# A change to a kernel

A Trainium2 kernel in raw Bass. Each change is traced through the code before it is run; then its result is given, and at the end why.

## The kernel

This version passes the check below. Parts that the changes do not touch are left out, as marked.

~~~python
from contextlib import ExitStack
import concourse.bass as bass
from concourse import mybir
P = 128
F32 = mybir.dt.float32
I32 = mybir.dt.int32
ALU = mybir.AluOpType
ACT = mybir.ActivationFunctionType
AX_X = mybir.AxisListType.X
GROUP = 4
GROUPS = 4
RING = GROUP * GROUPS
MIN_SLOTS = 20
TOP = 8
END_PARTS = ((0, 2), (2, 1), (3, 1))
OWN_SLOTS = 5
DICE_EPS = 0.001
BN_EPS = 1e-05
CHUNK = 256
FILLERS = (10, 5)
def recommender_kernel(nc, items, users, history, item_table, user_table, W1, b1, g1, be1, a1,
                       W2, b2, g2, be2, a2, W3, b3, out):
    B, HIST = history.shape
    N_ITEM, D = item_table.shape
    N_USER = user_table.shape[0]
    D_IN, D1 = W1.shape
    D2 = W2.shape[1]
    TILES = B // P
    KX, M1, M2 = D_IN // P, D1 // P, D2 // P
    spans = [(0, P), (P, P)] + [(b, CHUNK) for b in range(CHUNK, B, CHUNK)]
    N_SPANS = len(spans)
    NARROW = 2
    DIRECT = 4
    QUARTER = 4 * P
    Z_DVE = 2
    FIRST = 2 * P
    EARLY = 8
    LOW, HIGH = HIST // 2, HIST - MIN_SLOTS
    BINS = HIGH - LOW + 1
    LAST, LAST_ITEM = N_USER - 1, N_ITEM - 1
    SLOTS = TILES * HIST
    COLS = SLOTS + HIST + 2 * RING
    PAIRS = SLOTS // GROUP + TILES + 1
    assert D == P and D_IN == 3 * P and B % CHUNK == 0 and TILES * P == B
    assert CHUNK == 2 * P and N_USER % 2 == 0 and BINS * TILES <= 512 and 2 * TILES * TILES <= 512
    with ExitStack() as ctx:
        def sb(name, shape, dt=F32):
            return ctx.enter_context(nc.sbuf_tensor(name, shape, dt))
        def sem(name):
            return ctx.enter_context(nc.semaphore(name))
        h1 = sb("h1", [P, M1, B])
        w1 = sb("w1", [P, KX, D1])
        w2 = sb("w2", [P, M1, D2])
        wide = sb("wide", [P, 4 * B])
        work = sb("work", [P, 3 * M1 * CHUNK])
        WHOSE, OUT = HIST, HIST + 2
        ROW = HIST + 4
        people = wide[:, 0:TILES * ROW].rearrange("p (t x) -> p t x", x=ROW)
        at = TILES * ROW
        own_rows = [wide[:, at + i * TILES * D:at + (i + 1) * TILES * D].rearrange("p (s d) -> p s d", d=D) for i in range(2)]
        at += 2 * TILES * D
        slot_no = wide[:, at:at + COLS]
        at += COLS
        own_places = [room.rearrange("p (s b) -> p s b", b=P)
                      for room in (wide[:, at:at + OWN_SLOTS * P], work[:, 3 * M1 * CHUNK - OWN_SLOTS * P:3 * M1 * CHUNK])]
        assert at + OWN_SLOTS * P <= 4 * B
        n_idx = TILES * HIST
        assert 2 * M1 == TILES
        places = h1[:, :, B - 2 * P:B].rearrange("p m (j b) -> p m j b", b=P)
        assert n_idx <= B - 2 * P
        hist_raw = h1[:, 0, 0:n_idx].bitcast(I32)
        hist_fix = h1[:, 1, 0:n_idx]
        is_last = h1[:, 2, 0:n_idx]
        hist_low = h1[:, 3, 0:n_idx]
        bin_ranks = h1[:, 4, 0:BINS * TILES]
        slot_part = h1[:, 5, 0:TILES * TILES]
        reached = h1[:, 6, 0:BINS * TILES]
        stream = work[:, 0:COLS].bitcast(I32)
        raw = work[:, COLS:COLS + GROUP * PAIRS]
        score = work[:, COLS + GROUP * PAIRS:COLS + 2 * GROUP * PAIRS]
        assert COLS + 2 * GROUP * PAIRS <= 3 * M1 * CHUNK
        h2 = wide[:, 0:M2 * B].rearrange("p (m b) -> p m b", m=M2)
        dev = [work[:, i * M1 * CHUNK:(i + 1) * M1 * CHUNK] for i in range(3)]
        gate = h1.rearrange("p m b -> p (m b)")[:, 0:TILES * D2].rearrange("p (t f) -> p t f", f=D2)
        zw = h1.rearrange("p m b -> p (m b)")[:, TILES * D2:2 * TILES * D2].rearrange("p (m b) -> p m b", m=M2)
        assert 2 * TILES * D2 <= M1 * B
        back = w1.rearrange("p k n -> p (k n)")[:, 4 * CHUNK:4 * CHUNK + TILES * P].rearrange("p (t b) -> p t b", b=P)
        assert 4 * CHUNK + TILES * P <= KX * D1
        col_tree = w1.rearrange("p k n -> p (k n)")[:, 0:4 * CHUNK]
        ids_raw = sb("ids_raw", [P, 2 * TILES], I32)
        ids_fix = sb("ids_fix", [P, 2 * TILES])
        ids_far = sb("ids_far", [P, 2 * TILES])
        ids_upto = sb("ids_upto", [P, 2 * TILES])
        goes_on = sb("goes_on", [P, 2 * TILES])
        own_sum = sb("own_sum", [P, 2 * TILES])
        own_idx = sb("own_idx", [P, 2 * TILES], I32)
        next_row = sb("next_row", [P, 2, D])
        next_idx = sb("next_idx", [P, 2], I32)
        lasts_row = sb("lasts_row", [P, TILES])
        rank_row = sb("rank_row", [P, TILES])
        rank_sb = sb("rank_sb", [P, TILES])
        more_places = [sb(f"more_places{i}", [P, P]) for i in range(2)]
        own_rank = sb("own_rank", [P, 2, TILES])
        most_f = sb("most_f", [1, 2])
        more = sb("more", [1, 2], I32)
        half_no = sb("half_no", [P, 1])
        last_no = sb("last_no", [P, 1])
        bin_no = sb("bin_no", [P, BINS])
        col_no = sb("col_no", [P, P])
        tile_floor = sb("tile_floor", [P, TILES])
        not_after = sb("not_after", [P, TILES, TILES])
        not_before = sb("not_before", [P, P])
        bin_rows = sb("bin_rows", [P, BINS])
        bin_ends = sb("bin_ends", [P, BINS])
        bin_base = sb("bin_base", [P, BINS])
        whose = sb("whose", [P, TILES, 2])
        fewest = sb("fewest", [P, TILES])
        fewest_no = sb("fewest_no", [P, TILES])
        left = sb("left", [P, TILES])
        slots = sb("slots", [P, TILES])
        tile_slots = sb("tile_slots", [P, TILES], I32)
        ends_f = sb("ends_f", [P, TILES + 1])
        ends = sb("ends", [P, TILES + 1], I32)
        top = sb("top", [P, TOP])
        slot_idx = sb("slot_idx", [P, RING], I32)
        rows = sb("rows", [P, RING, D])
        dev_sq = rows.rearrange("p j d -> p (j d)")
        assert RING * D >= M1 * CHUNK
        prod = sb("prod", [P, GROUP, D])
        scaled = sb("scaled", [P, GROUP, D])
        ranked = sb("ranked", [P, 2, ROW])
        own = sb("own", [P, 2, D])
        last_row = sb("last_row", [P, D])
        last_item = sb("last_item", [P, D])
        last_prod = sb("last_prod", [P, D])
        last_score = sb("last_score", [P, 1])
        last_weight = sb("last_weight", [P, 1])
        last_scaled = sb("last_scaled", [P, D])
        both_T = sb("both_T", [P, 2 * P])
        pooled_T = sb("pooled_T", [P, P])
        ident = sb("ident", [P, P])
        mean_of1 = sb("mean_of1", [P, P])
        ones = sb("ones", [P, P])
        n_par = 3 * M1 + 4 * M2
        par_rows = sb("par_rows", [n_par, P])
        par = sb("par", [P, n_par])
        alphas = sb("alphas", [P, 2])
        rest = sb("rest", [P, 2])
        over = sb("over", [P, 2])
        bias3 = sb("bias3", [P, 1])
        stats1 = sb("stats1", [P, M1, TILES, 6])
        stats2 = sb("stats2", [P, M2, N_SPANS - 1, 6])
        mv = sb("mv", [P, M1, 2])
        mv_end = sb("mv_end", [P, M1, 2])
        bn_v = sb("bn_v", [P, M1])
        bn_s = sb("bn_s", [P, M1])
        bn_r = sb("bn_r", [P, M1])
        bn_m = sb("bn_m", [P, M1])
        scale1 = sb("scale1", [P, M1])
        shift1 = sb("shift1", [P, M1])
        scale2 = sb("scale2", [P, M2])
        shift2 = sb("shift2", [P, M2])
        col_sum = sb("col_sum", [P, CHUNK])
        sq_sum = sb("sq_sum", [P, CHUNK])
        var_eps = sb("var_eps", [P, 1])
        root = [sb(f"root{i}", [P, CHUNK]) for i in range(2)]
        stats3 = sb("stats3", [P, TILES, 6])
        mv3 = sb("mv3", [P, TILES, 2])
        var2 = sb("var2", [P, TILES])
        root2 = sb("root2", [P, TILES])
        inv2 = sb("inv2", [P, TILES])
        guess = sb("guess", [P, TILES - EARLY])
        minus_arg = sb("minus_arg", [P, TILES])
        y_sum = sb("y_sum", [P, TILES])
        root_dry = sb("root_dry", [P, 1])
        at_place = sb("at_place", [P, TILES, TILES])
        y_placed = sb("y_placed", [P, TILES, TILES])
        y_out = sb("y_out", [P, TILES])
        b1c, g1c, be1c = (par[:, i * M1:(i + 1) * M1] for i in range(3))
        b2c, g2c, be2c, w3c = (par[:, 3 * M1 + i * M2:3 * M1 + (i + 1) * M2] for i in range(4))
        ps = ctx.enter_context(nc.psum_tensor("ps", [P, 8, 512], F32))
        most_ps = ps[0:1, 0, 0:2 * P].rearrange("p (i b) -> p i b", b=P)
        bins_ps = ps[:, 2, 0:BINS]
        before_ps = ps[:, 2, 64:64 + BINS]
        ids_neg = ps[:, 1, 0:2 * TILES]
        ids_slot = ps[:, 1, 32:32 + 2 * TILES]
        ids_in = ps[:, 1, 64:64 + 2 * TILES]
        lasts = ps[:, 1, 96:96 + TILES]
        lasts_cut = ps[:, 1, 112:112 + TILES]
        rank = ps[:, 0, 2 * P:2 * P + TILES]
        rank_bins = ps[:, 1, 144:144 + TILES]
        same = ps[:, 1, 256:512].rearrange("p (t u) -> p t u", u=TILES)
        own_slots = [ps[:, 3, i * TILES * TILES:(i + 1) * TILES * TILES].rearrange("p (s t) -> p s t", t=TILES) for i in range(2)]
        hist_sign = [ps[:, 4 + 2 * i:6 + 2 * i, :].rearrange("p a f -> p (a f)")[:, 0:n_idx // 2] for i in range(2)]
        in_bin = ps[:, 4, 0:BINS * TILES].rearrange("p (c t) -> p c t", t=TILES)
        rows_ps = ps[:, 6, 0:ROW]
        own_ps = ps[:, 7, 0:2 * D]
        filler_ps = ps[:, 7, 3 * P:4 * P]
        par_ps = ps[:, 2, 256:256 + n_par]
        pooled_ps = ps[:, 1, 0:P]
        l1_ps = ps[:, 2:4, :].rearrange("p a (m b) -> p (a m) b", b=P)
        user_now = ps[:, 4, 0:D]
        turn_ps = ps[:, 5, 0:2 * P]
        l2_ps = [ps[:, 2 * i:2 * i + 2, :].rearrange("p a (m b) -> p (a m) b", b=CHUNK) for i in range(2)]
        idle_ps = ps[:, 0, 0:P]
        avg_ps = [ps[:, 4 + 3 * i, 0:CHUNK] for i in range(2)]
        inv_ps = [ps[:, 5, i * CHUNK:(i + 1) * CHUNK] for i in range(2)]
        var_ps = ps[:, 6, 0:CHUNK]
        counted_ps = [ps[:, i, :] for i in range(3)]
        turned_ps = [ps[:, 3 + i, :] for i in range(2)]
        y_ps = ps[:, 0, 0:TILES]
        weighted_ps = [ps[:, 5 + i, :] for i in range(3)]
        ids_loaded = sem("ids_loaded")
        hist_loaded = [sem(f"hist_loaded{i}") for i in range(2)]
        par_loaded = sem("par_loaded")
        alphas_loaded = sem("alphas_loaded")
        last_loaded = sem("last_loaded")
        w1_loaded = sem("w1_loaded")
        w2_loaded = sem("w2_loaded")
        consts_made = sem("consts_made")
        prep = sem("prep")
        slots_counted = sem("slots_counted")
        most_turned = sem("most_turned")
        most_ready = sem("most_ready")
        own_found = sem("own_found")
        next_found = [sem(f"next_found{i}") for i in range(2)]
        own_moved = [sem(f"own_moved{i}") for i in range(2)]
        own_landed = [sem(f"own_landed{i}") for i in range(2)]
        own_ranked = sem("own_ranked")
        dried = sem("dried")
        signs_made = sem("signs_made")
        hist_fixed = sem("hist_fixed")
        keys_low = sem("keys_low")
        keys_fixed = sem("keys_fixed")
        flags_set = sem("flags_set")
        bins_counted = sem("bins_counted")
        bins_summed = sem("bins_summed")
        places_found = sem("places_found")
        more_found = [sem(f"more_found{i}") for i in range(2)]
        more_used = [sem(f"more_used{i}") for i in range(2)]
        own_places_found = [sem(f"own_places_found{i}") for i in range(2)]
        whose_kept = sem("whose_kept")
        plan_ready = sem("plan_ready")
        par_turned = sem("par_turned")
        par_ready = sem("par_ready")
        own_placed = [sem(f"own_placed{i}") for i in range(2)]
        rows_placed = sem("rows_placed")
        tile_kept = sem("tile_kept")
        slot_no_made = sem("slot_no_made")
        turned = sem("turned")
        both_kept = sem("both_kept")
        top_found = sem("top_found")
        keys_cut = sem("keys_cut")
        sorted_out = sem("sorted_out")
        idx_ready = sem("idx_ready")
        landed = [sem(f"landed{j}") for j in range(RING)]
        arrived = sem("arrived")
        stream_over = sem("stream_over")
        user_set = sem("user_set")
        item_set = sem("item_set")
        user_kept = sem("user_kept")
        last_dotted = sem("last_dotted")
        last_weighed = sem("last_weighed")
        last_ready = sem("last_ready")
        multiplied = sem("multiplied")
        dotted = sem("dotted")
        scored = sem("scored")
        slot_scaled = sem("slot_scaled")
        rows_free = sem("rows_free")
        end_scaled = sem("end_scaled")
        end_multiplied = sem("end_multiplied")
        end_dotted = sem("end_dotted")
        end_scored = sem("end_scored")
        pair_summed = sem("pair_summed")
        pooled = sem("pooled")
        pooled_kept = sem("pooled_kept")
        l1_done = sem("l1_done")
        l1_kept = sem("l1_kept")
        stats_done = sem("stats_done")
        passed = sem("passed")
        aggregated = [sem(f"aggregated{n}") for n in (1, 2)]
        bn_rooted = [sem(f"bn_rooted{n}") for n in (1, 2)]
        bn_step = [sem(f"bn_step{n}") for n in (1, 2)]
        bn_ready = [sem(f"bn_ready{n}") for n in (1, 2)]
        normed_act = sem("normed_act")
        normed_other = sem("normed_other")
        normed_first = sem("normed_first")
        col_step = sem("col_step")
        col_summed = sem("col_summed")
        avg_ready = sem("avg_ready")
        dev_ready = sem("dev_ready")
        squared = sem("squared")
        sq_step = sem("sq_step")
        sq_summed = sem("sq_summed")
        var_ready = sem("var_ready")
        rooted = sem("rooted")
        inverted = sem("inverted")
        arg_ready = sem("arg_ready")
        gated = sem("gated")
        dice_done = sem("dice_done")
        l2_done = sem("l2_done")
        l2_kept = sem("l2_kept")
        l2_stats_done = sem("l2_stats_done")
        z_normed = sem("z_normed")
        z_first = sem("z_first")
        z_turned = sem("z_turned")
        z_weighted = sem("z_weighted")
        z_for_count = sem("z_for_count")
        z_counted = sem("z_counted")
        zw_pool = sem("zw_pool")
        guessed = sem("guessed")
        var2_ready = sem("var2_ready")
        rooted2 = sem("rooted2")
        inv2_step = sem("inv2_step")
        arg2_ready = sem("arg2_ready")
        gated2 = sem("gated2")
        y_summed = sem("y_summed")
        backs_made = sem("backs_made")
        y_moved = sem("y_moved")
        y_home = sem("y_home")
        y_kept = sem("y_kept")
        stored = sem("stored")
        N_CONSTS = 16
        N_FIRST, N_IDENT = 3, 5
        def hold(eng, semaphore, value):
            if not isinstance(value, int):
                eng.wait_ge(semaphore, value)
                eng.sem_inc(passed, 1)
            elif value > 0:
                eng.wait_ge(semaphore, value)
        def end_of(eng, t):
            return eng.value_load(ends[0:1, t + 1:t + 2], min_val=MIN_SLOTS * (t + 1), max_val=HIST * (t + 1))
        def more_of(eng, i):
            return eng.value_load(more[0:1, i:i + 1], min_val=1, max_val=TILES - OWN_SLOTS)
        def chunk(c):
            return slice(spans[c][0], spans[c][0] + spans[c][1])
        def tiles_of(c):
            return range(spans[c][0] // P, (spans[c][0] + spans[c][1]) // P)
        def dev_of(c):
            return dev[c % 3][:, 0:M1 * spans[c][1]]
        def by_block(flat, m):
            return flat.rearrange("p (m b) -> p m b", m=m)
        def stats_of(c):
            return () if c == 0 else (0, slice(0, CHUNK)) if c == 1 else (c - 1, chunk(c))
        def by_other(c):
            return range(3, M1) if c == 0 else range(0, M1) if c in (2, 4) else range(5, M1) if c == 3 else range(M1 - 2, M1)
        def others(c):
            return sum(len(by_other(x)) for x in range(1, c + 1))
        block = ctx.enter_context(nc.Block())
        @block.sync
# ... lines 351 to 373 left out
        def _(pool):
# ... lines 375 to 385 left out
            nc.gpsimd.memset(ones[:, :], 1.0).then_inc(consts_made, 1)
            nc.gpsimd.iota(bin_no[:, :], [[1, BINS]], base=LOW, channel_multiplier=0,
                           allow_small_or_imprecise_dtypes=True).then_inc(consts_made, 1)
            nc.gpsimd.memset(not_before[:, :], -1.0).then_inc(consts_made, 1)
# ... lines 390 to 405 left out
            def gather_own(i, of, idx):
                nc.gpsimd.indirect_dma_start(of, None, (user_table, item_table)[i],
                                             bass.IndirectOffsetOnAxis(idx, 0)).then_inc(own_landed[i], 16)
# ... lines 409 to 413 left out
            for i in range(2):
                with pool.Fori(0, more_of(pool, i)) as s:
                    hold(pool, own_moved[i], s + 1)
                    nc.gpsimd.tensor_copy(next_idx[:, i:i + 1], own_idx[:, bass.ds(s + (i * TILES + OWN_SLOTS), 1)]).then_inc(next_found[i], 1)
                    hold(pool, next_found[i], s + 1)
                    gather_own(i, next_row[:, i, :], next_idx[:, i:i + 1])
            def gather(q, j):
                s = q * GROUP + j
                nc.gpsimd.indirect_dma_start(rows[:, s, :], None, user_table,
                                             bass.IndirectOffsetOnAxis(slot_idx[:, s:s + 1], 0)).then_inc(landed[s], 16)
            def relay(q, count):
                for j in range(GROUP):
                    pool.wait_ge(landed[q * GROUP + j], count)
                    pool.sem_inc(arrived, 1)
# ... lines 428 to 435 left out
            assert RING == 16
            with pool.Fori(1, rings) as r:
                for q in range(GROUPS):
                    hold(pool, idx_ready, GROUPS * r + (q + 1))
# ... lines 440 to 450 left out
            def normalise(c):
                for k in by_other(c):
                    nc.gpsimd.tensor_scalar(h1[:, k, chunk(c)], h1[:, k, chunk(c)], scale1[:, k:k + 1],
                                            shift1[:, k:k + 1], ALU.mult, ALU.add).then_inc(normed_other, 1)
# ... lines 455 to 477 left out
        def _(dve):
# ... lines 479 to 497 left out
            def find_own(i, c, n, at):
                square = [P, TILES, TILES]
                nc.vector.tensor_tensor(own_slots[i], ids_slot[:, c].unsqueeze(1).to_broadcast(square),
                                        col_no[:, 0:TILES].unsqueeze(2).to_broadcast(square), ALU.is_equal).then_inc(prep, 1)
                dve.wait_ge(prep, at + 1)
                by_slot = slot_part.rearrange("p (s t) -> p s t", t=TILES)
                nc.vector.tensor_tensor(by_slot, own_slots[i], ids_fix[:, c].unsqueeze(1).to_broadcast(square), ALU.mult).then_inc(prep, 1)
                dve.wait_ge(prep, at + 2)
                nc.vector.tensor_reduce(own_sum[:, c], by_slot, AX_X, ALU.add).then_inc(prep, 1)
                dve.wait_ge(prep, at + 3)
                nc.vector.tensor_copy(own_idx[:, c], own_sum[:, c]).then_inc(own_found, 1)
# ... lines 509 to 529 left out
            dve.wait_ge(prep, 20)
            nc.vector.tensor_tensor(in_bin, lasts_cut.unsqueeze(1).to_broadcast([P, BINS, TILES]),
                                    bin_no[:, :].unsqueeze(2).to_broadcast([P, BINS, TILES]), ALU.is_equal).then_inc(prep, 1)
            dve.wait_ge(prep, 21)
            nc.vector.tensor_reduce(bin_rows[:, :], in_bin, AX_X, ALU.add).then_inc(bins_counted, 1)
# ... lines 535 to 542 left out
            dve.wait_ge(bins_summed, 2)
            nc.vector.tensor_tensor_scan(bin_ends[:, :], ones[:, 0:BINS], bins_ps, 0.0, ALU.mult, ALU.add).then_inc(prep, 1)
            dve.wait_ge(prep, 26)
            nc.vector.tensor_tensor(bin_base[:, :], bin_ends[:, :], before_ps, ALU.add).then_inc(prep, 1)
            dve.wait_ge(prep, 27)
            ranks3 = bin_ranks.rearrange("p (t c) -> p t c", c=BINS)
            nc.vector.tensor_tensor(ranks3, in_bin.rearrange("p c t -> p t c"),
                                    bin_base[:, :].unsqueeze(1).to_broadcast([P, TILES, BINS]), ALU.mult).then_inc(prep, 1)
            dve.wait_ge(prep, 28)
            nc.vector.tensor_reduce(rank_bins, ranks3, AX_X, ALU.add).then_inc(prep, 1)
            dve.wait_ge(prep, 29)
            nc.vector.tensor_tensor(rank, rank_bins, rank_row[:, :], ALU.add).then_inc(prep, 1)
            dve.wait_ge(prep, 30)
            def find_places(t, j):
                shape = [P, M1, P]
                nc.vector.scalar_tensor_tensor(places[:, :, j, :],
                                               rank.rearrange("p (m j) -> p m j", j=2)[:, :, j].unsqueeze(2).to_broadcast(shape),
                                               -float(t * P), col_no[:, 0:P].unsqueeze(1).to_broadcast(shape),
                                               ALU.add, ALU.is_equal).then_inc(places_found, 1)
            def find_own_places(i, t):
                shape = [P, OWN_SLOTS, P]
                nc.vector.scalar_tensor_tensor(own_places[i], own_rank[:, i, 0:OWN_SLOTS].unsqueeze(2).to_broadcast(shape),
                                               -float(t * P), col_no[:, 0:P].unsqueeze(1).to_broadcast(shape),
                                               ALU.add, ALU.is_equal).then_inc(own_places_found[i], 1)
                with dve.Fori(0, own_more[i]) as s:
                    hold(dve, more_used[i], own_more[i] * t + s + 1)
                    nc.vector.scalar_tensor_tensor(more_places[i][:, :], own_rank[:, i, bass.ds(s + OWN_SLOTS, 1)].to_broadcast([P, P]),
                                                   -float(t * P), col_no[:, 0:P],
                                                   ALU.add, ALU.is_equal).then_inc(more_found[i], 1)
# ... lines 572 to 581 left out
            def find_top(t, before):
                hold(dve, keys_cut, before)
                nc.vector.max(top[:, :], ranked[:, t % 2, 0:HIST]).then_inc(top_found, 1)
            def hand_top(col, before):
                hold(dve, top_found, before + 1)
                nc.vector.tensor_scalar(stream[:, bass.ds(col, TOP)], top[:, :], -1.0, float(LAST), ALU.mult, ALU.add).then_inc(sorted_out, 1)
            def cut_top(t, before):
                hold(dve, sorted_out, before + 1)
                of = ranked[:, t % 2, 0:HIST]
                nc.vector.match_replace(of, top[:, :], of, 0.0).then_inc(keys_cut, 1)
# ... lines 592 to 604 left out
            dve.wait_ge(prep, 33)
            by_tile = reached.rearrange("p (t c) -> p t c", c=BINS)
            nc.vector.tensor_tensor(by_tile, bin_ends[:, :].unsqueeze(1).to_broadcast([P, TILES, BINS]),
                                    tile_floor[:, :].unsqueeze(2).to_broadcast([P, TILES, BINS]), ALU.is_le).then_inc(prep, 1)
            dve.wait_ge(prep, 34)
            nc.vector.tensor_reduce(fewest[:, :], by_tile, AX_X, ALU.add).then_inc(prep, 1)
# ... lines 611 to 622 left out
            def slots_of(t):
                return dve.value_load(tile_slots[0:1, t:t + 1], min_val=MIN_SLOTS, max_val=HIST)
            def rounds_of(slots):
                return (slots + (TOP - 1)) >> 3
            begin = [0, slots_of(0)]
            first_rounds = rounds_of(begin[1])
            with dve.Fori(RING // TOP, first_rounds) as r:
                find_top(0, r)
                hand_top(r * TOP, r)
# ... lines 632 to 647 left out
            def layer1_stats(t):
                dve.wait_ge(l1_kept, M1 * (t + 1))
                for m in range(M1):
                    nc.vector.bn_stats(stats1[:, m, t, :], h1[:, m, t * P:(t + 1) * P]).then_inc(stats_done, 1)
# ... lines 652 to 672 left out
            def weigh_end(g, t, bound):
                for i, (j, n) in enumerate(END_PARTS):
                    hold(dve, arrived, g * GROUP + (j + n))
                    part = bass.ds(g * GROUP + (t * GROUP + j), n)
                    nc.vector.tensor_tensor(prod[:, j:j + n, :], rows[:, bass.ds((g & (GROUPS - 1)) * GROUP + j, n), :],
                                            user_now.unsqueeze(1).to_broadcast([P, n, D]), ALU.mult).then_inc(end_multiplied, 1)
                    dve.wait_ge(end_multiplied, i + 1)
                    nc.vector.tensor_reduce(raw[:, part], prod[:, j:j + n, :], AX_X, ALU.add).then_inc(end_dotted, 1)
                    dve.wait_ge(end_dotted, i + 1)
                    nc.vector.scalar_tensor_tensor(score[:, part], slot_no[:, bass.ds(g * GROUP + j, n)], bound, raw[:, part],
                                                   ALU.is_lt, ALU.mult).then_inc(end_scored, 1)
            sorted_before = [first_rounds]
            for t in range(TILES):
# ... lines 686 to 718 left out
                def group(r):
                    if isinstance(r, int) and not t:
                        return r
                    return (dve.snap(r + g0) if t else r).with_bounds(max_val=HIST * (t + 1) // GROUP - 1)
                from_begin = ends_f[:, t:t + 1]
                if last:
# ... lines 725 to 733 left out
                    nc.vector.tensor_tensor(means, means, b1c.unsqueeze(2).to_broadcast([P, M1, 2]), ALU.subtract).then_inc(bn_step[0], 1)
                    with dve.Fori(GROUPS, g1 - g0) as r:
                        weigh(group(r), t, ALU.is_ge, from_begin, True)
                else:
# ... lines 738 to 742 left out
                    if t == 0:
                        take_parameters()
                    with dve.Fori(2, rounds) as r:
                        weigh(group(r), t, ALU.is_ge, from_begin, True, r)
                    with dve.Fori(rounds, g1 - g0) as r:
                        weigh(group(r), t, ALU.is_ge, from_begin, True)
                if t + 2 < TILES:
# ... lines 750 to 789 left out
            def center(c):
                w = spans[c][1]
                dve.wait_ge(avg_ready, c + 1)
                if c >= 3:
                    dve.wait_ge(dice_done, 2 * (c - 2))
                nc.vector.tensor_tensor(by_block(dev_of(c), M1), h1[:, :, chunk(c)],
                                        avg_ps[c % 2][:, 0:w].unsqueeze(1).to_broadcast([P, M1, w]),
                                        ALU.subtract).then_inc(dev_ready, 1)
# ... lines 798 to 826 left out
            def invert(c):
                w = spans[c][1]
                dve.wait_ge(rooted, c + 1)
                nc.vector.reciprocal(inv_ps[c % 2][:, 0:w], root[c % 2][:, 0:w]).then_inc(inverted, 1)
            def scale(c):
                w = spans[c][1]
                dve.wait_ge(inverted, c + 1)
                nc.vector.tensor_tensor(by_block(dev_of(c), M1), by_block(dev_of(c), M1),
                                        inv_ps[c % 2][:, 0:w].unsqueeze(1).to_broadcast([P, M1, w]),
                                        ALU.mult).then_inc(arg_ready, 1)
            def mix(c):
                dve.wait_ge(gated, c + 1)
                if c == 0:
                    dve.wait_ge(par_ready, 6)
                for half in (slice(0, 4), slice(4, M1)):
                    nc.vector.scalar_tensor_tensor(h1[:, half, chunk(c)], by_block(dev_of(c), M1)[:, half, :], over[:, 0:1],
                                                   h1[:, half, chunk(c)], ALU.add, ALU.mult).then_inc(dice_done, 1)
            def count_chunk(c):
                at, users_at = stats_of(c)
                dve.wait_ge(l2_kept, M2 * (c + 1))
                for k in range(M2):
                    nc.vector.bn_stats(stats2[:, k, at, :], h2[:, k, users_at]).then_inc(l2_stats_done, 1)
# ... lines 849 to 901 left out
            def count(t):
                dve.wait_ge(z_for_count, t + 1)
                nc.vector.bn_stats(stats3[:, t, :], counted_ps[t % 3]).then_inc(z_counted, 1)
            def aggregate(t):
                dve.wait_ge(z_counted, t + 1)
                nc.vector.bn_aggr(mv3[:, t, :], stats3[:, t, :]).then_inc(bn_step[1], 1)
            def spread(of):
                dve.wait_ge(bn_step[1], M2 + 3 + of.stop)
                nc.vector.tensor_scalar(var2[:, of], mv3[:, of, 1], float(D2), D2 * DICE_EPS,
                                        ALU.mult, ALU.add).then_inc(var2_ready, 1)
            def make_args(of, before):
                dve.wait_ge(inv2_step, before)
                nc.vector.scalar_tensor_tensor(minus_arg[:, of], mv3[:, of, 0], -1.0, inv2[:, of],
                                               ALU.mult, ALU.mult).then_inc(arg2_ready, 1)
            def invert_root(of):
                y, v, x = inv2[:, of], var2[:, of], guess[:, :]
                dve.wait_ge(var2_ready, 2)
                nc.vector.tensor_scalar(y.bitcast(I32), v.bitcast(I32), -0.5, float(0x5f3759df), ALU.mult, ALU.add).then_inc(guessed, 1)
                for i in range(3):
                    dve.wait_ge(guessed, 3 * i + 1)
                    nc.vector.tensor_tensor(x, y, y, ALU.mult).then_inc(guessed, 1)
                    dve.wait_ge(guessed, 3 * i + 2)
                    nc.vector.scalar_tensor_tensor(x, x, -0.5, v, ALU.mult, ALU.mult).then_inc(guessed, 1)
                    dve.wait_ge(guessed, 3 * i + 3)
                    nc.vector.scalar_tensor_tensor(y, x, 1.5, y, ALU.add, ALU.mult).then_inc(guessed if i < 2 else inv2_step, 1)
            def sum_up(t):
                dve.wait_ge(gated2, t + 1)
                dve.wait_ge(z_weighted, t + 1)
                nc.vector.scalar_tensor_tensor(gate[:, t, :], gate[:, t, :], over[:, 1:2], weighted_ps[t % 3],
                                               ALU.add, ALU.mult, accum_out=y_sum[:, t:t + 1]).then_inc(y_summed, 1)
# ... lines 932 to 954 left out
        def _(act):
# ... lines 956 to 973 left out
            def keep_rows(t):
                act.wait_ge(rows_placed, t + 1)
                if t >= 2:
                    act.wait_ge(user_kept, t - 1)
                    act.wait_ge(item_set, t - 1)
                nc.scalar.activation(ranked[:, t % 2, :], rows_ps, ACT.Copy).then_inc(tile_kept, 1)
                nc.scalar.activation(whose[:, t, :], rows_ps[:, WHOSE:WHOSE + 2], ACT.Copy).then_inc(whose_kept, 1)
            keep_rows(0)
            act.wait_ge(most_ready, 1)
            for i in range(2):
                with act.Fori(0, more_of(act, i)) as s:
                    hold(act, own_landed[i], s * 16 + (OWN_SLOTS + 1) * 16)
                    nc.scalar.activation(own_rows[i][:, bass.ds(s + OWN_SLOTS, 1), :], next_row[:, i, :], ACT.Copy).then_inc(own_moved[i], 1)
# ... lines 987 to 990 left out
            def keep_layer1(t, first):
                act.wait_ge(l1_done, 2 * t + first // 4 + 1)
                if t == TILES - 1:
                    act.wait_ge(stats_done, M1 * t + first + 4)
                for m in range(first, first + 4):
                    nc.scalar.activation(h1[:, m, t * P:(t + 1) * P], l1_ps[:, m, :], ACT.Identity,
                                         bias=b1c[:, m:m + 1]).then_inc(l1_kept, 1)
            def scale_rows(g, t, after):
                by_slot = t == TILES - 1 and after is end_scaled
                if not by_slot:
                    hold(act, scored, g + (t + 1))
                for j in range(GROUP):
                    if by_slot:
                        act.wait_ge(end_scored, END_PARTS.index(max(part for part in END_PARTS if part[0] <= j)) + 1)
                    if j == 0:
                        hold(act, pair_summed, g + (t + 1))
                    nc.scalar.activation(scaled[:, j, :], rows[:, bass.ds((g & (GROUPS - 1)) * GROUP + j, 1), :], ACT.Copy,
                                         scale=score[:, bass.ds(g * GROUP + (t * GROUP + j), 1)]).then_inc(
                                             slot_scaled if j < GROUP - 1 else after, 1)
            for t in range(TILES):
# ... lines 1011 to 1017 left out
                for i in range(3):
# ... lines 1019 to 1022 left out
                    elif t:
                        keep_layer1(t - 1, 4 * i - 4)
                with act.Fori(g0 + 3, g1) as g:
                    scale_rows(g, t, rows_free)
                if t + 2 < TILES:
# ... lines 1028 to 1040 left out
            def normalise(c):
                for k in range(M1):
                    if k not in by_other(c):
                        nc.scalar.activation(h1[:, k, chunk(c)], h1[:, k, chunk(c)], ACT.Identity,
                                             bias=shift1[:, k:k + 1], scale=scale1[:, k:k + 1]).then_inc(normed_act, 1)
            def take_root(c):
                w = spans[c][1]
                act.wait_ge(var_ready, c + 1)
                if c >= 2:
                    act.wait_ge(inverted, c - 1)
                nc.scalar.activation(root[c % 2][:, 0:w], var_ps[:, 0:w], ACT.Sqrt, bias=var_eps[:, 0:1]).then_inc(rooted, 1)
            def square(c):
                if c:
                    act.wait_ge(sq_summed, c)
                else:
                    act.wait_ge(stream_over, 1)
                act.wait_ge(dev_ready, c + 1)
                nc.scalar.activation(dev_sq[:, 0:M1 * spans[c][1]], dev_of(c), ACT.Square).then_inc(squared, 1)
            def open_gate(c):
                act.wait_ge(arg_ready, c + 1)
                nc.scalar.activation(dev_of(c), dev_of(c), ACT.Sigmoid).then_inc(gated, 1)
            def keep_layer2(c):
                w = spans[c][1]
                for k in range(M2):
                    act.wait_ge(l2_done, 2 * c + k // 2 + 1)
                    nc.scalar.activation(h2[:, k, chunk(c)], l2_ps[c % 2][:, k, 0:w], ACT.Identity,
                                         bias=b2c[:, k:k + 1], scale=rest[:, 0:1]).then_inc(l2_kept, 1)
            normalise(0)
            normalise(1)
            square(0)
            normalise(3)
            take_root(0)
            square(1)
            open_gate(0)
            take_root(1)
            square(2)
            open_gate(1)
            take_root(2)
            keep_layer2(0)
            open_gate(2)
            for c in range(3, N_SPANS):
                square(c)
                keep_layer2(c - 2)
                take_root(c)
                if c + 2 < N_SPANS:
                    normalise(c + 2)
                open_gate(c)
            keep_layer2(N_SPANS - 2)
            keep_layer2(N_SPANS - 1)
            act.wait_ge(aggregated[1], 1)
            nc.scalar.activation(bn_s[:, 0:M2], bn_v[:, 0:M2], ACT.Sqrt).then_inc(bn_rooted[1], 1)
            act.wait_ge(bn_ready[1], 1)
            def normalise_z(k, of):
                nc.scalar.activation(h2[:, k, of], h2[:, k, of], ACT.Identity, bias=shift2[:, k:k + 1],
                                     scale=scale2[:, k:k + 1]).then_inc(z_normed, 1)
            for k in range(Z_DVE, M2):
                normalise_z(k, slice(0, FIRST))
            for k in range(M2):
                normalise_z(k, slice(FIRST, QUARTER))
            for q in range(1, B // QUARTER):
                for k in range(M2):
                    normalise_z(k, slice(q * QUARTER, (q + 1) * QUARTER))
                if q == B // QUARTER - 2:
                    act.wait_ge(var2_ready, 1)
                    nc.scalar.activation(root2[:, 0:EARLY], var2[:, 0:EARLY], ACT.Sqrt).then_inc(rooted2, 1)
            for t in range(TILES):
                if t == 0 or t == EARLY:
                    act.wait_ge(arg2_ready, 1 if t == 0 else 2)
                act.wait_ge(z_turned, t + 1)
                nc.scalar.activation(gate[:, t, :], turned_ps[t % 2], ACT.Sigmoid, bias=minus_arg[:, t:t + 1],
                                     scale=inv2[:, t:t + 1]).then_inc(gated2, 1)
        @block.tensor
        def _(pe):
            pe.wait_ge(consts_made, N_IDENT)
            pe.wait_ge(slots_counted, 1)
            for i in range(2):
                upto = ids_upto[:, (i + 1) * TILES - 1:(i + 1) * TILES]
                mm = nc.tensor.transpose(most_ps[:, i, :], upto, ident[:, :])
            mm.then_inc(most_turned, 1)
            pe.wait_ge(consts_made, N_CONSTS)
            def warm_up(count):
                for _ in range(count):
                    nc.tensor.matmul(filler_ps, ident[:, :], not_before[:, :], start=True, stop=True)
            pe.wait_ge(hist_fixed, 2)
            warm_up(FILLERS[0])
            pe.wait_ge(bins_counted, 1)
            nc.tensor.matmul(bins_ps, ones[:, :], bin_rows[:, :], start=True, stop=True).then_inc(bins_summed, 1)
            nc.tensor.matmul(before_ps, not_before[:, :], bin_rows[:, :], start=True, stop=True).then_inc(bins_summed, 1)
            warm_up(FILLERS[1])
            def place_keys(t, j):
                pe.wait_ge(places_found, 2 * t + 1 + j)
                if j == 0 and t:
                    pe.wait_ge(tile_kept, t)
                    pe.wait_ge(whose_kept, t)
                for m in range(M1):
                    mm = nc.tensor.matmul(rows_ps, places[:, m, j, :], people[:, 2 * m + j, :],
                                          start=(j == 0 and m == 0), stop=(j == 1 and m == M1 - 1), skip_group_check=True)
                if j == 1:
                    mm.then_inc(rows_placed, 1)
            def place_own(i, t):
                pe.wait_ge(own_places_found[i], t + 1)
                if t == 0:
                    hold(pe, own_moved[i], own_more[i] + 1)
                elif i == 0:
                    pe.wait_ge(user_kept, t)
                    pe.wait_ge(item_set, t)
                of = own_ps[:, i * D:(i + 1) * D]
                def first(s):
                    return nc.tensor.matmul(of, own_places[i][:, s, :], own_rows[i][:, s, :], start=(i == 0 and s == 0),
                                            stop=(i == 1 and s == OWN_SLOTS - 1), skip_group_check=True)
                first(0)
                with pe.Fori(0, own_more[i]) as s:
                    hold(pe, more_found[i], own_more[i] * t + s + 1)
                    nc.tensor.matmul(of, more_places[i][:, :], own_rows[i][:, bass.ds(s + OWN_SLOTS, 1), :], start=False, stop=False,
                                     skip_group_check=True).then_inc(more_used[i], 1)
                for s in range(1, OWN_SLOTS):
                    mm = first(s)
                mm.then_inc(own_placed[i], 1)
            for used in more_used:
                pe.sem_inc(used, 1)
            pe.wait_ge(keys_fixed, 2)
            pe.wait_ge(flags_set, 2)
            place_keys(0, 0)
            place_keys(0, 1)
            own_more = [more_of(pe, i) for i in range(2)]
            place_own(0, 0)
            pe.wait_ge(par_loaded, 16 * 7)
            nc.tensor.transpose(par_ps, par_rows[:, :], ident[0:n_par, 0:n_par]).then_inc(par_turned, 1)
            place_keys(1, 0)
            place_keys(1, 1)
            place_own(1, 0)
            pe.wait_ge(w1_loaded, 16)
            pe.wait_ge(plan_ready, 1)
            begin = [0]
            pe.sem_inc(pair_summed, 1)
            def keep_busy(count):
                for _ in range(count):
                    nc.tensor.matmul(idle_ps, ident[:, :], ident[:, :], start=True, stop=True)
            def layer1_own(t, blocks):
                if blocks.start == 0:
                    pe.wait_ge(both_kept, t + 1)
                if t:
                    pe.wait_ge(l1_kept, M1 * (t - 1) + blocks.stop)
                for m in blocks:
                    for k, of in ((0, P), (2, 0)):
                        nc.tensor.matmul(l1_ps[:, m, :], w1[:, k, m * P:(m + 1) * P], both_T[:, of:of + P],
                                         start=(k == 0 and m == blocks.start), stop=False, skip_group_check=True)
            def layer1_pooled(t):
                pe.wait_ge(pooled_kept, t + 1)
                for m in range(M1):
                    mm = nc.tensor.matmul(l1_ps[:, m, :], w1[:, 1, m * P:(m + 1) * P], pooled_T[:, :],
                                          start=False, stop=True, skip_group_check=True)
                    if m % 4 == 3:
                        mm.then_inc(l1_done, 1)
            def add_rows(g, t, end):
                for j in range(GROUP):
                    if j < GROUP - 1:
                        hold(pe, slot_scaled, g * (GROUP - 1) + (t * (GROUP - 1) + j + 1))
                    elif end:
                        pe.wait_ge(end_scaled, t + 1)
                    else:
                        hold(pe, rows_free, g + 1)
                    mm = nc.tensor.matmul(pooled_ps, scaled[:, j, :], ident[:, :], start=False, stop=False,
                                          skip_group_check=True)
                mm.then_inc(pair_summed, 1)
            for t in range(TILES):
                begin.append(end_of(pe, t))
                g0, g1 = begin[t] >> 2 if t else 0, begin[t + 1] >> 2
                pe.wait_ge(last_ready, t + 1)
                if t:
                    pe.wait_ge(pooled_kept, t)
                nc.tensor.matmul(pooled_ps, last_scaled[:, :], ident[:, :], start=True, stop=False,
                                 skip_group_check=True)
                add_rows(g0, t, False)
                pe.wait_ge(user_kept, t + 1)
                pe.wait_ge(item_set, t + 1)
                if t:
                    pe.wait_ge(both_kept, t)
                nc.tensor.transpose(turn_ps[:, 0:P], own[:, 0, :], ident[:, :])
                nc.tensor.transpose(turn_ps[:, P:2 * P], own[:, 1, :], ident[:, :]).then_inc(turned, 1)
                if t + 1 < TILES:
                    place_own(0, t + 1)
                if t:
                    layer1_pooled(t - 1)
                add_rows(g0 + 1, t, False)
                if t + 1 < TILES:
                    place_own(1, t + 1)
                if t + 2 < TILES:
                    place_keys(t + 2, 0)
                add_rows(g0 + 2, t, False)
                layer1_own(t, range(0, 4))
                add_rows(g0 + 3, t, False)
                layer1_own(t, range(4, M1))
                with pe.Fori(g0 + 4, g1) as g:
                    add_rows(g, t, False)
                if t + 2 < TILES:
                    place_keys(t + 2, 1)
                if t == TILES - 1:
                    keep_busy(8)
                add_rows(g1, t, True)
                pe.wait_ge(pair_summed, g1 + (t + 2))
                pe.sem_inc(pooled, 1)
            layer1_pooled(TILES - 1)
            keep_busy(12)
            pe.wait_ge(w2_loaded, 16)
            pe.wait_ge(slot_no_made, 3)
            pe.wait_ge(l1_kept, M1 * TILES)
            def product(c, o):
                w = spans[c][1]
                if o == 0 and c >= 2:
                    pe.wait_ge(l2_kept, M2 * (c - 1))
                for k in range(M1):
                    if o == 0 and k % 4 == 0:
                        pe.wait_ge(dice_done, 2 * c + k // 4 + 1)
                    mm = nc.tensor.matmul(l2_ps[c % 2][:, o, 0:w], w2[:, k, o * P:(o + 1) * P], h1[:, k, chunk(c)],
                                          start=(k == 0), stop=(k == M1 - 1))
                if o % 2:
                    mm.then_inc(l2_done, 1)
            def average(c, blocks):
                w = spans[c][1]
                if c >= 2:
                    pe.wait_ge(dev_ready, c - 1)
                for k in blocks:
                    if k in by_other(c):
                        pe.wait_ge(normed_other if c else normed_first, (others(c - 1) if c else 0) + k - by_other(c).start + 1)
                    else:
                        pe.wait_ge(normed_act, sum(M1 - len(by_other(x)) for x in range(c)) + k + 1)
                    mm = nc.tensor.matmul(avg_ps[c % 2][:, 0:w], mean_of1[:, :], h1[:, k, chunk(c)],
                                          start=(k == 0), stop=(k == M1 - 1))
                if blocks.stop == M1:
                    mm.then_inc(avg_ready, 1)
            def average_sum(c):
                pe.wait_ge(dev_ready, c - 1)
                pe.wait_ge(col_summed, c - DIRECT + 1)
                nc.tensor.matmul(avg_ps[c % 2][:, 0:spans[c][1]], mean_of1[:, :], col_sum[:, 0:spans[c][1]],
                                 start=True, stop=True).then_inc(avg_ready, 1)
            def variance(c):
                w = spans[c][1]
                if c:
                    pe.wait_ge(rooted, c)
                pe.wait_ge(sq_summed, c + 1)
                nc.tensor.matmul(var_ps[:, 0:w], ones[:, :], sq_sum[:, 0:w], start=True, stop=True).then_inc(var_ready, 1)
            average(0, range(M1))
            average(1, range(M1))
            average(2, range(0, 5))
            variance(0)
            average(2, range(5, M1))
            average(3, range(M1))
            variance(1)
            for o in range(M2):
                product(0, o)
            variance(2)
            for o in range(M2):
                product(1, o)
            for c in range(2, N_SPANS):
                product(c, 0)
                if c + 1 < N_SPANS:
                    variance(c + 1)
                product(c, 1)
                if c + 2 < N_SPANS:
                    average_sum(c + 2)
                product(c, 2)
                product(c, 3)
            def turn_to_count(t):
                if t * P == FIRST:
                    pe.wait_ge(z_normed, 2 * M2 - Z_DVE)
                elif t % (QUARTER // P) == 0:
                    pe.wait_ge(z_normed, (M2 * (t * P // QUARTER + 1) if t else 0) + M2 - Z_DVE)
                if t >= 3:
                    pe.wait_ge(z_counted, t - 2)
                for k in range(M2):
                    mm = nc.tensor.transpose(counted_ps[t % 3][:, k * P:(k + 1) * P], h2[:, k, t * P:(t + 1) * P], ident[:, :])
                mm.then_inc(z_for_count, 1)
            def turn(t):
                if t >= 2:
                    pe.wait_ge(gated2, t - 1)
                for k in range(M2):
                    mm = nc.tensor.transpose(turned_ps[t % 2][:, k * P:(k + 1) * P], h2[:, k, t * P:(t + 1) * P], ident[:, :])
                mm.then_inc(z_turned, 1)
            def turn_weighted(t):
                pe.wait_ge(zw_pool, M2 * (t * P // QUARTER + 1))
                if t >= 3:
                    pe.wait_ge(y_summed, t - 2)
                for k in range(M2):
                    mm = nc.tensor.transpose(weighted_ps[t % 3][:, k * P:(k + 1) * P], zw[:, k, t * P:(t + 1) * P], ident[:, :])
                mm.then_inc(z_weighted, 1)
            HOME = 8
            def move_home(t):
                pe.wait_ge(y_moved, t + 1)
                mm = nc.tensor.matmul(y_ps, back[:, t, :], y_placed[:, t, :], start=(t == 0), stop=(t == TILES - 1),
                                      skip_group_check=True)
                if t == TILES - 1:
                    mm.then_inc(y_home, 1)
            pe.wait_ge(l2_kept, M2 * N_SPANS)
            pe.wait_ge(z_first, Z_DVE)
            for t in range(TILES - 4):
                turn_to_count(t)
            turn(0)
            turn(1)
            for t in range(3):
                turn_weighted(t)
            for t in range(TILES - 4, TILES):
                turn_to_count(t)
            for t in range(2, TILES):
                turn(t)
                if t >= 6:
                    turn_weighted(t - 3)
                if t == HOME:
                    pe.wait_ge(backs_made, 2 * TILES)
                    pe.wait_ge(z_counted, TILES)
                if t >= HOME:
                    move_home(t - HOME)
            for t in range(TILES - 3, TILES):
                turn_weighted(t)
            for t in range(TILES - HOME, TILES):
                move_home(t)
_INS = ['r_items', 'r_users', 'r_history_users', 'L0_rec_item_table', 'L0_rec_user_table', 'L0_rec_W1', 'L0_rec_b1',
        'L0_rec_g1', 'L0_rec_be1', 'L0_rec_a1', 'L0_rec_W2', 'L0_rec_b2', 'L0_rec_g2', 'L0_rec_be2', 'L0_rec_a2',
        'L0_rec_W3', 'L0_rec_b3']
_OUTS = [((2048, 1), 'float32')]
def kernel(**inputs):
    import numpy as _np
    import concourse.bacc as _bacc
    from concourse import mybir as _mybir
    from concourse.bass_utils import run_bass_kernel_spmd as _run
    nc = _bacc.Bacc("TRN2", target_bir_lowering=False, num_devices=1)
    arrays, args = {}, []
    for name in _INS:
        a = _np.ascontiguousarray(inputs[name])
        arrays[f"in_{name}_dram"] = a
        args.append(nc.dram_tensor(f"in_{name}_dram", a.shape, _mybir.dt.from_np(a.dtype), kind="ExternalInput").ap())
    for i, (shape, dtype) in enumerate(_OUTS):
        dt = _mybir.dt.from_np(_np.dtype(dtype))
        args.append(nc.dram_tensor(f"out_{i}_dram", shape, dt, kind="ExternalOutput").ap())
    recommender_kernel(nc, *args)
    r = _run(nc, [arrays], core_ids=[0])
    got = tuple(r.results[0][f"out_{i}_dram"] for i in range(len(_OUTS)))
    return got[0]
~~~

## The check

Each version is built for the chip and then run in the instruction-level simulator with its race detector on. The run must end, and the outputs must be finite and agree with the reference within bounds. A version can fail by a data race, a semaphore race, a deadlock, NaN or inf, wrong values, a read of memory that it has not written, or a refusal by the build. The simulator fills memory that was never written with NaN and refuses most reads of bytes that still belong to an earlier tile.

## Change 1, to the kernel above

~~~diff
--- before.py
+++ after.py
@@ -187,7 +187,7 @@
         ids_in = ps[:, 1, 64:64 + 2 * TILES]
         lasts = ps[:, 1, 96:96 + TILES]
         lasts_cut = ps[:, 1, 112:112 + TILES]
-        rank = ps[:, 0, 2 * P:2 * P + TILES]
+        rank = ps[:, 4, BINS * TILES:(BINS + 1) * TILES]
         rank_bins = ps[:, 1, 144:144 + TILES]
         same = ps[:, 1, 256:512].rearrange("p (t u) -> p t u", u=TILES)
         own_slots = [ps[:, 3, i * TILES * TILES:(i + 1) * TILES * TILES].rearrange("p (s t) -> p s t", t=TILES) for i in range(2)]
@@ -1203,9 +1203,14 @@
                     mm = nc.tensor.matmul(pooled_ps, scaled[:, j, :], ident[:, :], start=False, stop=False,
                                           skip_group_check=True)
                 mm.then_inc(pair_summed, 1)
+            BETWEEN = 4
+            IN_LOOP = 10
             for t in range(TILES):
                 begin.append(end_of(pe, t))
                 g0, g1 = begin[t] >> 2 if t else 0, begin[t + 1] >> 2
+                if t == 0:
+                    with pe.Fori(0, 10):
+                        keep_busy(4)
                 pe.wait_ge(last_ready, t + 1)
                 if t:
                     pe.wait_ge(pooled_kept, t)
@@ -1229,12 +1234,16 @@
                     place_keys(t + 2, 0)
                 add_rows(g0 + 2, t, False)
                 layer1_own(t, range(0, 4))
+                keep_busy(BETWEEN)
                 add_rows(g0 + 3, t, False)
                 layer1_own(t, range(4, M1))
+                keep_busy(BETWEEN)
                 with pe.Fori(g0 + 4, g1) as g:
                     add_rows(g, t, False)
+                    keep_busy(IN_LOOP)
                 if t + 2 < TILES:
                     place_keys(t + 2, 1)
+                    keep_busy(BETWEEN)
                 if t == TILES - 1:
                     keep_busy(8)
                 add_rows(g1, t, True)
~~~

### Trace

1. The diff, hunk by hunk.
 - Hunk 1: `rank` moves from bank 0, columns 256 to 271, to bank 4, columns `BINS * TILES` to `(BINS + 1) * TILES`.
 - Hunk 2: constants `BETWEEN = 4` and `IN_LOOP = 10`, and for t = 0 a ten-trip PE loop of `keep_busy(4)`.
 - Hunk 3: `keep_busy` after both `layer1_own` halves, inside the group loop and after `place_keys(t + 2, 1)`. All write `idle_ps`, bank 0, columns 0 to 127. No semaphore, wait or increment changes.

2. Does `rank` stay inside bank 4? B = 2048 from the output shape, so TILES = 16. HIST is not printed. `assert at + OWN_SLOTS * P <= 4 * B` gives 16(HIST+4) + 4096 + 17·HIST + 32 + 640 <= 8192, so HIST is at most 101. HIST 100 or 101 gives BINS = 31 and `rank` at 496:512, the last 16 columns of the bank. Smaller HIST gives no more bins. No permitted HIST runs past 512.

3. Does `rank` overlap `in_bin`? `in_bin` ends at `BINS * TILES`, where `rank` begins. `in_bin` is last shown read by the `ranks3` product, with `prep` 28 waited before the reduction. `rank` is written after `dve.wait_ge(prep, 29)` and first used after `dve.wait_ge(prep, 30)`. Disjoint and ordered.

4. Does it overlap `user_now`, bank 4 columns 0 to 127? This matters because `find_places(t, j)` must supply t = 2 to 15 for `place_keys(t + 2, ...)`, after `user_now` of tile 0 is set. BINS >= 8 puts `rank` at 128 or higher; HIST = 50 would give BINS = 6, `rank` at 96:112, and corruption. The layout points to a larger HIST: `hist_sign` takes two banks for `n_idx // 2` columns, needless at 400 columns, and the second `own_places` is put in `work` although both rooms would fit `wide` at HIST = 50 (5842 + 1280 = 7122 <= 8192). At HIST = 100 the one room ends at 8132 and a second does not fit. So HIST near 100 is likely, with `rank` at 496:512, clear of `user_now`. This is an inference, not a printed line.

5. `hist_sign[0]` at HIST = 100 covers 800 columns from bank 4, including 496:512. `in_bin` already overwrites that bank on VectorE earlier than `rank` does. Any access to `hist_sign[0]` ordered before `in_bin` is ordered before `rank`. The lines of its readers are left out.

6. Can another engine touch bank 4 while VectorE reads `rank`? The Trainium skill's PSUM page says that two engines in one bank and quadrant collide even at different columns. PE first writes bank 4 in `average(0, ...)`, whose waits on `normed_act` and `normed_first` put it after the stream. `turn_ps` is bank 5, `rows_ps` bank 6, `own_ps` bank 7. The writer of `user_now` and the reader for `user_kept` are in left-out lines. `keep_rows` on ScalarE waits on both `user_kept` and `item_set`, which fits VectorE producing both; VectorE then owns bank 4 during the stream. That remains the open point.

7. New PE writes to bank 0. `most_ps` sits there, read for `most_f` before `more` is made. PE has already loaded `more` and passed `keys_fixed`, `plan_ready` and `places_found` when the first filler starts. The old `rank` would have collided with fillers during the stream; its move removes that VectorE use. `y_ps`, `l2_ps[0]` and `counted_ps[0]` come later on the same PE queue, whose matmuls complete in order.

8. Accumulation. Each filler has `start=True`, clearing written-bits of bank 0 only, as the PSUM page states for trn2. Open groups are `pooled_ps` in bank 1, `l1_ps` in banks 2 and 3, and `rows_ps` in bank 6. In tile 2, the fillers between `add_rows(g0 + 2)` and `add_rows(g0 + 3)` leave bank 1 intact. The last tile behaves likewise.

9. Operands and counts. `ident` is waited for with `N_IDENT`; 128 by 128 fp32 into 128 columns is legal. `keep_busy` is defined before the loop. Fillers neither wait nor increment, so `add_rows` counts such as `g * (GROUP - 1) + ...` stand and no cycle forms. For `rank`, VectorE's add has one PSUM tensor input, `rank_bins`, and an fp32 output; `find_places` reads one PSUM input beside `col_no` in SBUF.

10. Weighing. The riskiest access is `rank` beside `user_now` in bank 4. `BINS * TILES` keeps it apart if BINS is at least 8, which the layout suggests, and VectorE seems to be the only engine in that bank during the stream. Failing that, wrong values or a bank conflict would come first. The fillers themselves close cleanly. A pass is forecast.

Verdict before the run: it passes the check (chance of passing: 73 in 100).

### Result

The version passed the check. It also gave the right result on a Trainium2 chip.

## Why change 1 passed

A near version failed with a data race:

~~~text
PsumBankConflict: PSUM bank conflict (core 0): DVE READ(ps) and the earlier PE WRITE(ps) both use PSUM bank 0, partitions 0-31, and nothing orders them: the earlier instruction is PE instruction #84 and engine DVE is only synchronized with PE instructions through #64.
Prior Instruction I-14156 :  PE Matmult out=[dt.float32@ps_set:[[4096, 128], [1, 128]]] in=[dt.float32@ident_set:[[128, 128], [1, 128]], dt.float32@ident_set:[[128, 128], [1, 128]]] start_tensor_calc=True stop_tensor_calc=True tile_size=(128, 128) tile_position=(0, 0) 
[cut]
~~~

From that version to this one:

~~~diff
--- before.py
+++ after.py
@@ -188,5 +188,5 @@
         lasts = ps[:, 1, 96:96 + TILES]
         lasts_cut = ps[:, 1, 112:112 + TILES]
-        rank = ps[:, 0, 2 * P:2 * P + TILES]
+        rank = ps[:, 4, BINS * TILES:(BINS + 1) * TILES]
         rank_bins = ps[:, 1, 144:144 + TILES]
         same = ps[:, 1, 256:512].rearrange("p (t u) -> p t u", u=TILES)
~~~

The risk is VectorE reading `rank` while PE runs fillers. `find_places` reads `rank` far into the stream. When the first filler starts, PE has waited only for `place_keys(0, …)` and `place_keys(1, …)`, that is 4 of the 32 `places_found` increments.

The near version differs only in `rank = ps[:, 0, 2 * P:2 * P + TILES]`. Its message names bank 0 and a PE Matmult with `ident` as both inputs and 128 output columns, which matches `keep_busy` into `idle_ps`. PE instruction #84 lies beyond #64, the last one DVE is synchronized with. The reading instruction is cut; `find_places` is likely. The columns do not overlap, but the PSUM page and the message both judge by bank and quadrant.

`rank = ps[:, 4, BINS * TILES:(BINS + 1) * TILES]` takes `rank` out of the fillers' bank. PE's printed writes first reach bank 4 in `average(0, …)`, after the stream. `in_bin` ends where `rank` begins, and `prep` 28 and 29 separate their uses.

The base kernel held both in bank 0 safely for these reads: its first `keep_busy` is at t = 15, after `place_keys(15, 1)` at t = 13 had waited for all 32 `places_found`.

Each filler's `start=True` clears written-bits in bank 0 only, so `pooled_ps`, `l1_ps`, `rows_ps` and `own_ps` keep their sums.

The trace in hindsight. The forecast was right. Step 7 decided it: moving `rank` removes the VectorE reads beside the fillers, which the near run confirms.

Step 2 is false: "HIST 100 or 101 gives BINS = 31" and "No permitted HIST runs past 512". At 101, LOW = 50 and HIGH = 81, so BINS = 32 and `rank` would be 512:528. The printed asserts allow that: 33·101 + 4832 = 8165, and 32·16 = 512.

Step 4 guessed HIST near 100 from the layout, and step 6 inferred the engine that writes `user_now` from left-out lines. The pass shows that this test's shapes and orders raise no reported fault there; it does not print HIST or that engine.

To carry over. When PE filler matmuls are added earlier in a kernel, check by bank and quadrant, not by column, what VectorE still reads in the filler's bank, and how many of those reads PE has waited for.
